# A change to a kernel

A Trainium2 kernel in Tile. Each change is traced through the code before it is run; then its result is given, and at the end why.

## The inputs

From the reference program:

~~~python
kernel_name = 'mk_hybrid_d1_jaxref_r8_f080b5'
_drawn_inputs = setup_inputs
def setup_inputs(seed: int=0):
    np.random.seed(seed)
    _w = jnp.asarray
    def _L0_attn_a_setup():
        import jax, jax.numpy as jnp
        import numpy as np
        EMB, KDIM, B, S = (128, 64, 8, 256)
        key = jax.random.key(seed)
        kx, kq, kk, kv1, kv2 = jax.random.split(key, 5)
        def xavier(k, shape):
            fan_in, fan_out = shape
            lim = (6.0 / (fan_in + fan_out)) ** 0.5
            return jax.random.uniform(k, shape, jnp.float32, -lim, lim)
        return {'x': jax.random.normal(kx, (B, S, EMB), jnp.float32), 'w_q': xavier(kq, (EMB, KDIM)), 'w_k': xavier(kk, (EMB, KDIM)), 'w_v1': xavier(kv1, (EMB, KDIM)), 'w_v2': xavier(kv2, (KDIM, EMB))}
    _L0_attn_a_in = _L0_attn_a_setup()
    def _L0_attn_b_setup():
        import math
        import jax, jax.numpy as jnp
        import numpy as np
        B, C, D = (4, 256, 128)
        DQ = DV = 64
        H = 16
        key = jax.random.key(seed)
        kx, kq, kk, kv, kw = jax.random.split(key, 5)
        x = jax.random.normal(kx, (B, C, D), dtype=jnp.float32)
        Q = jax.random.normal(kq, (DQ, D, H), dtype=jnp.float32) / math.sqrt(D)
        K = jax.random.normal(kk, (DQ, D, H), dtype=jnp.float32) / math.sqrt(D)
        V = jax.random.normal(kv, (DV, D, H), dtype=jnp.float32) / math.sqrt(D)
        W = jax.random.normal(kw, (D, DV, H), dtype=jnp.float32) / math.sqrt(DV)
        return {'x': x, 'Q': Q, 'K': K, 'V': V, 'W': W}
    _L0_attn_b_in = _L0_attn_b_setup()
    def _L0_ffn_setup():
        import jax, jax.numpy as jnp
        import numpy as np
        TOP_K = 2
        key = jax.random.key(seed)
        ks = jax.random.split(key, 5)
        B, S, D, H, E = (2, 256, 128, 352, 8)
        x = jax.random.normal(ks[0], (B, S, D), dtype=jnp.float32)
        Wg = jax.random.normal(ks[1], (E, D), dtype=jnp.float32) * 0.02
        W1 = jax.random.normal(ks[2], (E, H, D), dtype=jnp.float32) * 0.02
        W2 = jax.random.normal(ks[3], (E, H, D), dtype=jnp.float32) * 0.02
        W3 = jax.random.normal(ks[4], (E, D, H), dtype=jnp.float32) * 0.02
        return {'x': x, 'Wg': Wg, 'W1': W1, 'W2': W2, 'W3': W3}
    _L0_ffn_in = _L0_ffn_setup()
    _d = {'L0_attn_a_x': _L0_attn_a_in['x'], 'L0_attn_a_w_q': _L0_attn_a_in['w_q'], 'L0_attn_a_w_k': _L0_attn_a_in['w_k'], 'L0_attn_a_w_v1': _L0_attn_a_in['w_v1'], 'L0_attn_a_w_v2': _L0_attn_a_in['w_v2'], 'L0_attn_b_Q': _L0_attn_b_in['Q'], 'L0_attn_b_K': _L0_attn_b_in['K'], 'L0_attn_b_V': _L0_attn_b_in['V'], 'L0_attn_b_W': _L0_attn_b_in['W'], 'L0_ffn_Wg': _L0_ffn_in['Wg'], 'L0_ffn_W1': _L0_ffn_in['W1'], 'L0_ffn_W2': _L0_ffn_in['W2'], 'L0_ffn_W3': _L0_ffn_in['W3']}
    _x0 = _d['L0_attn_a_x']
    _d['L0_attn_a_x'] = jax.random.normal(jax.random.fold_in(jax.random.key(seed), 1), (8, 512, 128), dtype=_x0.dtype)
    del _x0
    return _d
def setup_inputs(seed=0):
    import zlib
    import numpy as np
    out = dict(_drawn_inputs(seed))
    spreads = {}
    factors = {'L0_attn_b_Q': 8.0,
     'L0_attn_b_K': 8.0,
     'L0_ffn_Wg': 7.452,
     'L0_ffn_W1': 6.702,
     'L0_ffn_W2': 6.659,
     'L0_ffn_W3': 6.679}
    for name, (base, spread) in spreads.items():
        noise = np.random.default_rng([zlib.crc32(name.encode()), seed]).standard_normal(out[name].shape)
        drawn = base * np.exp(spread * noise) if base else spread * noise
        out[name] = jnp.asarray(drawn.astype(out[name].dtype))
    for name, factor in factors.items():
        out[name] = (out[name] * factor).astype(out[name].dtype)
    return out
~~~

## The kernel

This version passes the check below.

~~~python
from contextlib import ExitStack
import concourse.bass as bass
import concourse.tile as tile
from concourse import bass_utils, mybir
from concourse.bass import ds
from concourse.masks import make_identity
from concourse._compat import with_exitstack
F32 = mybir.dt.float32
F32R = mybir.dt.float32r
BF16 = mybir.dt.bfloat16
I32 = mybir.dt.int32
U32 = mybir.dt.uint32
AF = mybir.ActivationFunctionType
ALU = mybir.AluOpType
AX = mybir.AxisListType
PSUM = bass.MemoryType.PSUM
DRAM = bass.MemoryType.DRAM
P = 128
NB, S, D = 8, 512, 128
NH, DH = 16, 64
E, HID = 8, 352
HID2 = 2 * HID
NEG = -1.0e30
HB = 4
HT = HB * S
HC = HT // P
NY = 6
YW = 4 * (D + 2)
MANUAL = None
NSLOT = 2 * HT // P + E - 1
XW = D + 2
@with_exitstack
def tile_block(
    ctx: ExitStack,
    tc: tile.TileContext,
    x: bass.AP,
    wqk_a: bass.AP,
    wv1t: bass.AP,
    wv2: bass.AP,
    qt: bass.AP,
    kt: bass.AP,
    vt: bass.AP,
    wt: bass.AP,
    wgt: bass.AP,
    w12t: bass.AP,
    w3t: bass.AP,
    out: bass.AP,
):
    nc = tc.nc
    cp = ctx.enter_context(tc.tile_pool(name="cp", bufs=1))
    xp = ctx.enter_context(tc.tile_pool(name="xp", bufs=1))
    ap = ctx.enter_context(tc.tile_pool(name="ap", bufs=2))
    mp = ctx.enter_context(tc.tile_pool(name="mp", bufs=2))
    sp = ctx.enter_context(tc.tile_pool(name="sp", bufs=4))
    pa = ctx.enter_context(tc.tile_pool(name="pa", bufs=3, space=PSUM))
    pt = ctx.enter_context(tc.tile_pool(name="pt", bufs=3, space=PSUM))
    py = ctx.enter_context(tc.tile_pool(name="py", bufs=1, space=PSUM))
    pd = ctx.enter_context(tc.tile_pool(name="pd", bufs=1, space=PSUM))
    dp = ctx.enter_context(tc.tile_pool(name="dp", bufs=1, space=DRAM))
    def psA(name):
        return pa.tile([P, 512], F32, tag="a", name=name)
    def psT(name):
        return pt.tile([P, 512], F32, tag="t", name=name)
    def psY(name):
        return py.tile([P, 512], F32, tag="y", name=name)
    xcur = []
    for b in range(NB):
        t = xp.tile([P, 4, D], F32, tag=f"x{b}", name=f"x{b}")
        eng = nc.sync if b % 2 == 0 else nc.scalar
        eng.dma_start(t, x[b * S : (b + 1) * S, :].rearrange("(c p) d -> p c d", p=P))
        xcur.append(t)
    ident = cp.tile([P, P], F32, name="ident")
    make_identity(nc, ident)
    identb = cp.tile([P, P], BF16, name="identb")
    nc.vector.tensor_copy(identb, ident)
    maskb = cp.tile([P, P], BF16, name="maskb")
    nc.gpsimd.memset(maskb, 0.0)
    nc.gpsimd.affine_select(
        out=maskb, in_=maskb, compare_op=ALU.is_ge, fill=NEG, base=0,
        pattern=[[-1, P]], channel_multiplier=1,
    )
    trib = cp.tile([P, P], BF16, name="trib")
    nc.gpsimd.memset(trib, 1.0)
    nc.gpsimd.affine_select(
        out=trib, in_=trib, compare_op=ALU.is_gt, fill=0.0, base=0,
        pattern=[[1, P]], channel_multiplier=-1,
    )
    onesb = cp.tile([P, P], BF16, name="onesb")
    nc.gpsimd.memset(onesb, 1.0)
    mhalf = cp.tile([P, 4], F32, name="mhalf")
    nc.gpsimd.memset(mhalf, -0.5)
    iota8 = cp.tile([P, HC, E], F32, name="iota8")
    nc.gpsimd.iota(iota8, pattern=[[0, HC], [1, E]], base=0, channel_multiplier=0,
                   allow_small_or_imprecise_dtypes=True)
    eden = cp.tile([P, 2, 32], F32, name="eden")
    nc.gpsimd.memset(eden, 0.0)
    nc.gpsimd.memset(eden[:, 0, :], 1.0)
    nc.gpsimd.memset(eden[:, 0, 1:2], 0.0)
    nc.gpsimd.memset(eden[:, 0, 3:4], 0.0)
    nc.gpsimd.memset(eden[:, 1, 1:2], 1.0)
    nc.gpsimd.memset(eden[:, 1, 3:4], 1.0)
    sel = cp.tile([P, 4, P], F32R, name="sel")
    for p in range(4):
        for u in range(2):
            h = 2 * p + u
            r = 32 * (h % 4) + h // 4
            nc.vector.tensor_add(sel[:, p, u * 64 : u * 64 + 64],
                                 ident[:, r : r + 1].to_broadcast([P, 64]),
                                 ident[:, r + 2 : r + 3].to_broadcast([P, 64]))
    def split(hi, lo, src):
        nc.vector.tensor_copy(hi, src)
        nc.vector.tensor_sub(lo, src, hi.bitcast(F32))
    wa_hi = cp.tile([P, P], F32R, name="wa_hi")
    wa_lo = cp.tile([P, P], F32R, name="wa_lo")
    wa = ap.tile([P, 1280], F32, tag="pe", bufs=3, name="wa")
    nc.sync.dma_start(wa[:, 0:P], wqk_a)
    split(wa_hi, wa_lo, wa[:, 0:P])
    wv1s = cp.tile([DH, D], F32, name="wv1s")
    nc.scalar.dma_start(wv1s, wv1t)
    wv2s = cp.tile([DH, D], F32, name="wv2s")
    nc.scalar.dma_start(wv2s, wv2)
    wv = cp.tile([P, D], F32, name="wv")
    pwv = psA("pwv")
    nc.tensor.matmul(pwv[:, 0:D], wv1s, wv2s, start=True, stop=True)
    nc.vector.tensor_copy(wv, pwv[:, 0:D])
    wg = cp.tile([P, E], F32, name="wg")
    nc.sync.dma_start(wg, wgt)
    zed = ap.tile([P, 1280], F32, tag="pe", bufs=3, name="zed")
    nc.gpsimd.memset(zed, 0.0)
    xs_d, ys_d = [], []
    for u in range(2):
        t = dp.tile([NSLOT * P, XW], F32, name=f"xs{u}")
        for s0 in range(0, NSLOT, 9):
            n = min(9, NSLOT - s0)
            nc.scalar.dma_start(
                t[s0 * P : (s0 + n) * P, :].rearrange("(c p) d -> p c d", p=P),
                zed[:, 0 : n * XW].rearrange("p (c d) -> p c d", d=XW))
        xs_d.append(t)
        ys_d.append(dp.tile([2 * HT + NSLOT * P, D], F32, name=f"ys{u}"))
    ipos = cp.tile([P, NSLOT], F32, name="ipos")
    nc.gpsimd.iota(ipos, pattern=[[P, NSLOT]], base=0, channel_multiplier=1,
                   allow_small_or_imprecise_dtypes=True)
    idc = cp.tile([P, HC, 2], F32, name="idc")
    nc.gpsimd.iota(idc, pattern=[[2 * P, HC], [1, 2]], base=0, channel_multiplier=2,
                   allow_small_or_imprecise_dtypes=True)
    w12_hi = cp.tile([P, E, HID2], F32R, name="w12_hi")
    w12_lo = cp.tile([P, E, HID2], F32R, name="w12_lo")
    w3 = cp.tile([P, E, 3, D], F32, name="w3")
    wq_hi = cp.tile([P, NH * DH], F32R, name="wq_hi")
    wq_lo = cp.tile([P, NH * DH], F32R, name="wq_lo")
    wk_hi = cp.tile([P, NH * DH], F32R, name="wk_hi")
    wk_lo = cp.tile([P, NH * DH], F32R, name="wk_lo")
    wvb_hi = cp.tile([P, NH * DH], F32R, name="wvb_hi")
    wvb_lo = cp.tile([P, NH * DH], F32R, name="wvb_lo")
    wo = cp.tile([P, 8, D], F32, name="wo")
    def load_w12(e):
        st = ap.tile([P, 1280], F32, tag="pe", bufs=3, name=f"st12_{e}")
        nc.sync.dma_start(st[:, 0:HID2], w12t[:, e, :])
        split(w12_hi[:, e, :], w12_lo[:, e, :], st[:, 0:HID2])
    def load_w3():
        nc.gpsimd.memset(w3[0:32, :, 2, :], 0.0)
        for c in range(2):
            nc.sync.dma_start(w3[:, :, c, :], w3t[c * P : (c + 1) * P, :, :])
        nc.sync.dma_start(w3[32:P, :, 2, :], w3t[2 * P : HID, :, :])
    def load_b():
        for j, (hi, lo, src) in enumerate(((wq_hi, wq_lo, qt), (wk_hi, wk_lo, kt), (wvb_hi, wvb_lo, vt))):
            for k in range(2):
                st = ap.tile([P, 1280], F32, tag="pe", bufs=3, name=f"stb_{j}_{k}")
                nc.sync.dma_start(st[:, 0:512], src[:, k * 512 : (k + 1) * 512])
                split(hi[:, k * 512 : (k + 1) * 512], lo[:, k * 512 : (k + 1) * 512], st[:, 0:512])
        nc.sync.dma_start(wo, wt.rearrange("(p r) d -> r p d", r=P))
    def merge(*lists):
        keyed = []
        for n, l in enumerate(lists):
            for k, f in enumerate(l):
                keyed.append(((k + 0.5) / len(l), n, f))
        keyed.sort(key=lambda z: z[:2])
        return [z[2] for z in keyed]
    def run(tasks):
        for f in tasks:
            f()
    def ln_stats(b, st, tagn):
        xt = xcur[b]
        stt = sp.tile([P, 4, 6], F32, tag="st", name=f"st_{tagn}", bufs=2)
        mv = sp.tile([P, 4, 2], F32, tag="mv", name=f"mv_{tagn}", bufs=2)
        for c in range(4):
            nc.vector.bn_stats(stt[:, c, :], xt[:, c, :])
            nc.vector.bn_aggr(mv[:, c, :], stt[:, c, :])
        ve = sp.tile([P, 4], F32, tag="ve", name=f"ve_{tagn}", bufs=2)
        nc.vector.tensor_scalar(ve, mv[:, :, 1], 1e-5, None, op0=ALU.add)
        nc.gpsimd.tensor_tensor(st[:, :, 1], ve, mhalf, op=ALU.pow)
        nc.vector.scalar_tensor_tensor(st[:, :, 0], mv[:, :, 0], -1.0, st[:, :, 1],
                                       op0=ALU.mult, op1=ALU.mult)
    def layernorm(b, tagn, st=None):
        if st is None:
            st = sp.tile([P, 4, 2], F32, tag="ls", name=f"ls_{tagn}", bufs=2)
        ln_stats(b, st, tagn)
        xn = ap.tile([P, 4, D], F32, tag="xn", bufs=1, name=f"xn_{tagn}")
        for c in range(4):
            nc.scalar.activation(xn[:, c, :], xcur[b][:, c, :], AF.Identity,
                                 bias=st[:, c, 0:1], scale=st[:, c, 1:2])
        return xn
    def xT_of(xn, tagn, want32):
        px = psA(f"px_{tagn}")
        for c in range(4):
            nc.tensor.transpose(px[:, c * P : (c + 1) * P], xn[:, c, :], ident)
        x32 = None
        if want32:
            x32 = ap.tile([P, S], F32, tag="xT32", bufs=2, name=f"xT32_{tagn}")
            nc.scalar.copy(x32, px)
        return px, x32
    def xT_split(px, tagn):
        xhi = ap.tile([P, S], F32R, tag="xThi", name=f"xThi_{tagn}")
        xlo = ap.tile([P, S], F32R, tag="xTlo", name=f"xTlo_{tagn}")
        nc.scalar.copy(xhi, px)
        nc.vector.tensor_sub(xlo, px, xhi.bitcast(F32))
        return xhi, xlo
    rt = cp.tile([P, S], F32, name="rt")
    nc.vector.tensor_copy(rt, zed[:, 0:S])
    NR = 4
    R1, R2, L1, L2 = [], [], [], []
    for i in range(NR):
        R1.append(cp.tile([P, S], F32R, name=f"R1_{i}"))
        R2.append(cp.tile([P, S], F32R, name=f"R2_{i}"))
        L1.append(cp.tile([P, S], F32R, name=f"L1_{i}"))
        L2.append(cp.tile([P, S], F32R, name=f"L2_{i}"))
        nc.vector.tensor_copy(R2[i][64:P, :], zed[64:P, 0:S])
        nc.vector.tensor_copy(L2[i][64:P, :], zed[64:P, 0:S])
        nc.vector.tensor_scalar(L2[i][64:65, :], zed[64:65, 0:S], 1.0, None, op0=ALU.add)
    def put_q(i, ps, r):
        nc.scalar.copy(R1[i][0:64, :], ps[r : r + 64, :])
        nc.vector.tensor_sub(R1[i][64:P, :], ps[r : r + 64, :], R1[i][0:64, :].bitcast(F32))
        nc.sync.dma_start(R2[i][0:64, :].bitcast(F32), R1[i][0:64, :].bitcast(F32))
    def put_k(i, ps, r):
        nc.scalar.copy(L1[i][0:64, :], ps[r : r + 64, :])
        if i % 2 == 0:
            nc.scalar.copy(L1[i][64:P, :], ps[r : r + 64, :])
        else:
            nc.sync.dma_start(L1[i][64:P, :].bitcast(F32), L1[i][0:64, :].bitcast(F32))
        nc.vector.tensor_sub(L2[i][0:64, :], ps[r : r + 64, :], L1[i][0:64, :].bitcast(F32))
    def max_tasks(i, nm, tagn):
        r1, l1 = R1[i], L1[i]
        def block(q):
            n = (q + 1) * P
            p1 = psA(f"s{q}_{tagn}")
            nc.tensor.matmul(p1[:, 0 : max(n, 256)], r1[:, q * P : q * P + P], l1[:, 0 : max(n, 256)],
                             start=True, stop=False)
            nc.tensor.matmul(p1[:, n - P : n], identb, maskb, start=False, stop=True)
            nc.vector.tensor_reduce(nm[:, q : q + 1], p1[:, 0:n], axis=AX.X, op=ALU.max,
                                    negate=True)
        return [lambda q=q: block(q) for q in range(4)]
    def put_max(ids, nm, tagn):
        n = 4 * len(ids)
        pm = psA(f"pm_{tagn}")
        nc.tensor.transpose(pm[0:n, 0:P], nm[:, 0:n], ident)
        mt = sp.tile([4, P], F32R, tag="mt", name=f"mt_{tagn}", bufs=1)
        nc.scalar.copy(mt[0:n, :], pm[0:n, 0:P])
        for j, i in enumerate(ids):
            nc.sync.dma_start(R2[i][64:65, :].rearrange("a (c t) -> a c t", c=4).bitcast(F32),
                              mt[4 * j : 4 * j + 4, :].bitcast(F32))
    OFF = (0, 512, 1024, 896)
    def exp_tasks(i, scale, pe, tagn):
        r1, r2, l1, l2 = R1[i], R2[i], L1[i], L2[i]
        def part(dst, blocks):
            ps = psT(f"sT{dst}_{tagn}")
            for c, q0, o in blocks:
                n = S - q0
                nc.tensor.matmul(ps[:, o : o + n], l1[:, c * P : c * P + P], r1[:, q0:S],
                                 start=True, stop=False)
                nc.tensor.matmul(ps[:, o : o + n], l2[:, c * P : c * P + P], r2[:, q0:S],
                                 start=False, stop=True)
            n = 384 if dst else 512
            o = P if dst == 896 else 0
            nc.scalar.activation(pe[:, dst : dst + n], ps[:, o : o + n], AF.Exp, scale=scale)
        return [lambda: part(0, ((0, 0, 0),)), lambda: part(512, ((1, 128, 0),)),
                lambda: part(896, ((3, 256, 0), (2, 256, 256)))]
    def causal(out_, in_, blocks=1):
        pat = [[1, P]] if blocks == 1 else [[0, blocks], [1, P]]
        nc.gpsimd.affine_select(out=out_, in_=in_, compare_op=ALU.is_ge, fill=0.0, base=0,
                                pattern=pat, channel_multiplier=-1)
    def mask_exps(pe):
        d = pe[:, 0:1024].rearrange("p (a n) -> p a n", n=512)[:, :, 0:P]
        causal(d, d, 2)
        causal(pe[:, 1024:1152], pe[:, 1024:1152])
        causal(pe[:, 896:1024], pe[:, 896:1024])
    ast = {}
    def a_norm(b):
        ast["xn", b] = layernorm(b, f"a{b}")
    def a_xt(b):
        px, x32 = xT_of(ast.pop(("xn", b)), f"a{b}", True)
        ast["x", b] = (x32,) + xT_split(px, f"a{b}")
    def a_proj(b):
        i = b % NR
        x32, xhi, xlo = ast.pop(("x", b))
        pp = psT(f"pqk_{b}")
        nc.tensor.matmul(pp, wa_hi, xhi, start=True, stop=False)
        nc.tensor.matmul(pp, wa_hi, xlo, start=False, stop=False)
        nc.tensor.matmul(pp, wa_lo, xhi, start=False, stop=True)
        put_q(i, pp, 0)
        put_k(i, pp, 64)
        pv = psA(f"pva_{b}")
        for c in range(4):
            nc.tensor.matmul(pv[:, c * P : (c + 1) * P], x32[:, c * P : (c + 1) * P], wv,
                             start=True, stop=True)
        va = ap.tile([P, YW], F32, tag="yr", name=f"va_{b}", bufs=NY).rearrange("p (c n) -> p c n", c=4)
        nc.gpsimd.memset(va[:, :, D : D + 1], 1.0)
        nc.scalar.copy(va[:, :, 0:D], pv.rearrange("p (c d) -> p c d", c=4))
        ast["v", b] = va
    def a_max(b):
        i = b % NR
        nm = sp.tile([P, 8], F32, tag="nm", name=f"nma_{b}")
        run(max_tasks(i, nm, f"a{b}"))
        put_max((i,), nm, f"a{b}")
    def a_exp(b):
        i = b % NR
        pe = ap.tile([P, 1280], F32, tag="pe", bufs=3, name=f"pea_{b}")
        run(exp_tasks(i, DH ** -0.5, pe, f"a{b}"))
        mask_exps(pe)
        ast["pe", b] = pe
    def a_out(b):
        pe = ast.pop(("pe", b))
        va = ast.pop(("v", b))
        xnew = xcur[b]
        for g in range(2):
            pz = psY(f"pza_{b}_{g}")
            pz3 = pz[:, 0:258].rearrange("p (q n) -> p q n", q=2)
            for j in range(2):
                q = 2 * g + j
                for c in range(q + 1):
                    o = OFF[c] + (q - c) * P
                    nc.tensor.matmul(pz3[:, j, :], pe[:, o : o + P], va[:, c, 0 : D + 1],
                                     start=(c == 0), stop=(c == q))
            rd = sp.tile([P, 2], F32, tag="rd", name=f"rda_{b}_{g}")
            nc.vector.reciprocal(rd, pz3[:, :, D])
            for j in range(2):
                q = 2 * g + j
                nc.vector.scalar_tensor_tensor(xnew[:, q, :], pz3[:, j, 0:D], rd[:, j : j + 1],
                                               xnew[:, q, :], op0=ALU.mult, op1=ALU.add)
    bst = {}
    st_half = [dict(), dict()]
    def norm_tasks(u, k, tagn):
        s = st_half[u]
        def f0():
            if k == 0:
                s["st"] = mp.tile([P, HC, 2], F32, tag="lsh", name=f"lsh_{tagn}")
                s["mx"] = mp.tile([P, HC, 8], F32, tag="mx", bufs=1, name=f"mx_{tagn}")
                s["mi"] = mp.tile([P, HC, 8], U32, tag="mi", bufs=1, name=f"mi_{tagn}")
            s["xn", k] = layernorm(u * HB + k, f"{tagn}_{k}", s["st"][:, 4 * k : 4 * k + 4, :])
        def f1():
            s["x32", k] = xT_of(s.pop(("xn", k)), f"{tagn}_{k}", True)[1]
        def f2():
            x32 = s.pop(("x32", k))
            pg = psA(f"pg_{tagn}_{k}")
            for c in range(4):
                nc.tensor.matmul(pg[:, c * E : (c + 1) * E], x32[:, c * P : (c + 1) * P], wg,
                                 start=True, stop=True)
            sc = sp.tile([P, 4, E], F32, tag="sc", name=f"sc_{tagn}_{k}")
            nc.vector.tensor_copy(sc, pg[:, 0 : 4 * E].rearrange("p (c e) -> p c e", e=E))
            for c in range(4):
                nc.vector.max(s["mx"][:, k * 4 + c, :], sc[:, c, :])
                nc.vector.max_index(s["mi"][:, k * 4 + c, :], s["mx"][:, k * 4 + c, :], sc[:, c, :])
        return [f0, f1, f2]
    def moe_route(u, tagn):
        s = st_half[u]
        mf = mp.tile([P, HC, 2], F32, tag="mf", name=f"mf_{tagn}")
        nc.vector.tensor_copy(mf, s["mi"][:, :, 0:2])
        oh = []
        for j in range(2):
            t = mp.tile([P, HC, E], F32, tag=f"oh{j}", name=f"oh{j}_{tagn}", bufs=1)
            nc.vector.tensor_tensor(t, iota8, mf[:, :, j : j + 1].to_broadcast([P, HC, E]),
                                    op=ALU.is_equal)
            oh.append(t)
        ob = mp.tile([P, HC, E], BF16, tag="ob", name=f"ob_{tagn}", bufs=1)
        nc.vector.tensor_add(ob, oh[0], oh[1])
        pr = psA(f"pr_{tagn}")
        obf = ob.rearrange("p c e -> p (c e)")
        nc.tensor.matmul(pr[:, 0 : HC * E], trib, obf, start=True, stop=True)
        nc.tensor.matmul(pr[:, HC * E : 2 * HC * E], onesb, obf, start=True, stop=True)
        tot = pr[:, HC * E : 2 * HC * E].rearrange("p (c e) -> p c e", e=E)
        a = mp.tile([P, HC + 1, E], F32, tag="sa", name=f"sa_{tagn}", bufs=1)
        bt = mp.tile([P, HC + 1, E], F32, tag="sb", name=f"sb_{tagn}", bufs=1)
        nc.vector.memset(a[:, 0:1, :], 0.0)
        nc.vector.memset(bt[:, 0:1, :], 0.0)
        nc.vector.tensor_copy(a[:, 1:, :], tot)
        d = 1
        cur, nxt = a, bt
        while d < HC:
            nc.vector.tensor_copy(nxt[:, 1 : 1 + d, :], cur[:, 1 : 1 + d, :])
            nc.vector.tensor_add(nxt[:, 1 + d :, :], cur[:, 1 + d :, :], cur[:, 1 : 1 + HC - d, :])
            cur, nxt = nxt, cur
            d *= 2
        ci = sp.tile([P, E], I32, tag="ci", name=f"ci_{tagn}")
        nc.vector.tensor_scalar(ci, cur[:, HC, :], float(P - 1), None, op0=ALU.add)
        cs = sp.tile([P, E], I32, tag="cs", name=f"cs_{tagn}")
        nc.vector.tensor_scalar(cs, ci, 7, 7, op0=ALU.arith_shift_right, op1=ALU.logical_shift_left)
        base = sp.tile([P, E + 1], F32, tag="base", name=f"base_{tagn}")
        nc.vector.memset(base[:, 0:1], 0.0)
        nc.vector.tensor_copy(base[:, 1:], cs)
        b2 = sp.tile([P, E + 1], F32, tag="base2", name=f"base2_{tagn}")
        nc.vector.memset(b2[:, 0:1], 0.0)
        bc, bn = base, b2
        d = 1
        while d < E:
            nc.vector.tensor_copy(bn[:, 1 : 1 + d], bc[:, 1 : 1 + d])
            nc.vector.tensor_add(bn[:, 1 + d :], bc[:, 1 + d :], bc[:, 1 : 1 + E - d])
            bc, bn = bn, bc
            d *= 2
        pos = nxt[:, 0:HC, :]
        nc.vector.tensor_add(pos, pr[:, 0 : HC * E].rearrange("p (c e) -> p c e", e=E), cur[:, 0:HC, :])
        nc.vector.tensor_add(pos, pos, bc[:, 0:E].unsqueeze(1).to_broadcast([P, HC, E]))
        s["pos"] = []
        for j in range(2):
            nc.vector.tensor_mul(oh[j], oh[j], pos)
            pf = sp.tile([P, HC], F32, tag="pf", name=f"pf{j}_{tagn}")
            nc.vector.reduce_sum(pf, oh[j], axis=AX.X)
            pi = mp.tile([P, HC], I32, tag=f"pi{j}", name=f"pi{j}_{tagn}")
            nc.vector.tensor_copy(pi, pf)
            s["pos"].append(pi)
        end = sp.tile([P, E], F32, tag="end", name=f"end_{tagn}")
        nc.vector.tensor_add(end, bc[:, 0:E], cur[:, HC, :])
        geb = ap.tile([P, S], F32, tag="sm", name=f"geb_{tagn}", bufs=2)[:, 0 : NSLOT * E].rearrange(
            "p (s e) -> p s e", e=E)
        gee = ap.tile([P, S], F32, tag="sm", name=f"gee_{tagn}", bufs=2)[:, 0 : NSLOT * E].rearrange(
            "p (s e) -> p s e", e=E)
        ip = ipos.unsqueeze(2).to_broadcast([P, NSLOT, E])
        nc.vector.tensor_tensor(geb, ip, bc[:, 0:E].unsqueeze(1).to_broadcast([P, NSLOT, E]), op=ALU.is_ge)
        sf = sp.tile([1, NSLOT], F32, tag="sf", name=f"sf_{tagn}", bufs=1)
        nc.vector.reduce_sum(sf, geb[0:1, :, 1:E], axis=AX.X)
        si = mp.tile([1, NSLOT], I32, tag="si", name=f"si_{tagn}")
        nc.vector.tensor_copy(si, sf)
        s["slot"] = si
        nc.vector.tensor_tensor(gee, ip, end.unsqueeze(1).to_broadcast([P, NSLOT, E]), op=ALU.is_lt)
        nc.vector.tensor_mul(gee, gee, geb)
        va = mp.tile([P, NSLOT], F32, tag="va", name=f"va_{tagn}")
        nc.vector.reduce_sum(va, gee, axis=AX.X)
        tr = mp.tile([P, NSLOT], F32, tag="tr", name=f"tr_{tagn}")
        nc.vector.tensor_scalar(tr, ipos, float(2 * HT), None, op0=ALU.add)
        tv = mp.tile([P, NSLOT], F32, tag="tv", name=f"tv_{tagn}", bufs=1)
        nc.vector.tensor_mul(tv, tr, va)
        nc.vector.tensor_sub(tr, tr, tv)
        s["va"], s["tr"] = va, tr
    def moe_scatter(u, c, tagn):
        s = st_half[u]
        g = f"sc_{tagn}"
        if c % 2 == 0:
            s["xs"] = ap.tile([P, YW], F32, tag="yr", bufs=NY, name=f"xs_{tagn}_{c}").rearrange(
                "p (c j n) -> p c j n", c=2, j=2)
        xs = s["xs"][:, c % 2, :, :]
        b, c4 = u * HB + c // 4, c % 4
        nc.scalar.activation(xs[:, :, 0:D], xcur[b][:, c4, :].unsqueeze(1).to_broadcast([P, 2, D]),
                             AF.Identity, bias=s["st"][:, c, 0:1], scale=s["st"][:, c, 1:2])
        nc.vector.tensor_copy(xs[:, :, D], idc[:, c, :])
        nc.vector.tensor_copy(xs[:, :, D + 1], s["mx"][:, c, 0:2])
        for j in range(2):
            ins = nc.gpsimd.indirect_dma_start(
                xs_d[u][:, :], bass.IndirectOffsetOnAxis(ap=s["pos"][j][:, c : c + 1], axis=0),
                xs[:, j, :], None)
            if c or j:
                tc.declare_no_dep(ins.ins, group=g, reason="every row is written once")
            tc.add_to_no_dep_group(g, ins.ins)
    def slot_load(u, k, tagn):
        s = st_half[u]
        xb = sp.tile([P, XW], F32, tag="xb", bufs=5, name=f"xb_{tagn}_{k}")
        nc.sync.dma_start(xb, xs_d[u][k * P : (k + 1) * P, :])
        s["xb", k] = xb
    def slot_t(u, k, tagn):
        s = st_half[u]
        xb = s["xb", k]
        px = psA(f"pxs_{tagn}_{k}")
        nc.tensor.transpose(px[:, 0:P], xb[:, 0:D], ident)
        ii = sp.tile([P, 1], I32, tag="ii", bufs=5, name=f"ii_{tagn}_{k}")
        nc.vector.scalar_tensor_tensor(ii, xb[:, D : D + 1], s["va"][:, k : k + 1], s["tr"][:, k : k + 1],
                                       op0=ALU.mult, op1=ALU.add)
        s["ii", k] = ii
        xh = ap.tile([P, S], F32R, tag="xThi", name=f"xh_{tagn}_{k}")[:, 0:P]
        xl = ap.tile([P, S], F32R, tag="xTlo", name=f"xl_{tagn}_{k}")[:, 0:P]
        nc.scalar.copy(xh, px[:, 0:P])
        nc.vector.tensor_sub(xl, px[:, 0:P], xh.bitcast(F32))
        s["xhl", k] = (xh, xl)
    def slot_h(u, k, tagn):
        s = st_half[u]
        xh, xl = s.pop(("xhl", k))
        e = nc.tensor.value_load(s["slot"][0:1, k : k + 1], min_val=0, max_val=E - 1)
        s["e", k] = e
        pg = psT(f"pgt_{tagn}_{k}")
        pu = psT(f"pup_{tagn}_{k}")
        for ps, o in ((pg, 0), (pu, HID)):
            nc.tensor.matmul(ps[:, 0:HID], xh, w12_hi[:, ds(e, 1), o : o + HID], start=True, stop=False)
            nc.tensor.matmul(ps[:, 0:HID], xh, w12_lo[:, ds(e, 1), o : o + HID], start=False, stop=False)
        for ps, o in ((pg, 0), (pu, HID)):
            nc.tensor.matmul(ps[:, 0:HID], xl, w12_hi[:, ds(e, 1), o : o + HID], start=False, stop=True)
        hh = ap.tile([P, 1280], F32, tag="pe", name=f"hh_{tagn}_{k}", bufs=3)
        sg = hh[:, 0:HID]
        nc.scalar.activation(sg, pg[:, 0:HID], AF.Silu)
        ac = hh[:, HID:HID2]
        nc.vector.tensor_mul(ac, pu[:, 0:HID], sg)
        s["ac", k] = hh
    def slot_y(u, k, tagn):
        s = st_half[u]
        hh = s.pop(("ac", k))
        ac = hh[:, HID:HID2]
        e = s.pop(("e", k))
        pc = psA(f"pac_{tagn}_{k}")
        for c, o in enumerate((0, P, HID - P)):
            nc.tensor.transpose(pc[:, c * P : (c + 1) * P], ac[:, o : o + P], ident)
        at = hh[:, 768 : 768 + 3 * P].rearrange("p (c t) -> p c t", c=3)
        if k % 2 == 0:
            nc.scalar.copy(hh[:, 768 : 768 + 3 * P], pc[:, 0 : 3 * P])
        else:
            nc.vector.tensor_copy(hh[:, 768 : 768 + 3 * P], pc[:, 0 : 3 * P])
        yy = psY(f"pys_{tagn}_{k}")
        for c in range(3):
            nc.tensor.matmul(yy[:, 0:D], at[:, c, :], w3[:, ds(e, 1), c, :],
                             start=(c == 0), stop=(c == 2))
        yb = ap.tile([P, S], F32, tag="sm", name=f"yb_{tagn}_{k}", bufs=2)[:, 0:D]
        w = s.pop(("xb", k))[:, D + 1 : D + 2]
        if k % 2 == 0:
            nc.vector.tensor_scalar(yb, yy[:, 0:D], w, None, op0=ALU.mult)
        else:
            nc.scalar.activation(yb, yy[:, 0:D], AF.Copy, scale=w)
        ins = nc.gpsimd.indirect_dma_start(
            ys_d[u][:, :], bass.IndirectOffsetOnAxis(ap=s.pop(("ii", k)), axis=0), yb, None)
        g = f"sy_{tagn}"
        if k:
            tc.declare_no_dep(ins.ins, group=g, reason="every row is written once")
        tc.add_to_no_dep_group(g, ins.ins)
    def slot_steps(u, tagn):
        n = NSLOT
        steps = []
        for k in range(n + 4):
            def f(k=k):
                if k < n:
                    slot_load(u, k, tagn)
                if 2 <= k < n + 2:
                    slot_t(u, k - 2, tagn)
                if 3 <= k < n + 3:
                    slot_h(u, k - 3, tagn)
                if 4 <= k:
                    slot_y(u, k - 4, tagn)
            steps.append(f)
        return steps
    def combine_tasks(u, tagn, last=False):
        s = st_half[u]
        def load(k):
            yy = ap.tile([P, 1280], F32, tag="pe", bufs=3, name=f"yy_{tagn}_{k}")[:, 0:1024].rearrange(
                "p (c j d) -> p c j d", c=4, j=2)
            nc.sync.dma_start(yy, ys_d[u][2 * k * S : 2 * (k + 1) * S, :].rearrange(
                "(c p j) d -> p c j d", p=P, j=2))
            s["yy", k] = yy
        def add(k):
            yy = s.pop(("yy", k))
            b = u * HB + k
            for j in range(2):
                nc.vector.tensor_add(xcur[b], xcur[b], yy[:, :, j, :])
            if last:
                nc.sync.dma_start(out[b * S : (b + 1) * S, :].rearrange("(c p) d -> p c d", p=P), xcur[b])
        tasks = []
        for k in range(HB + 1):
            if k < HB:
                tasks.append(lambda k=k: load(k))
            if k:
                tasks.append(lambda k=k: add(k - 1))
        return tasks
    def route_tasks(u, tagn):
        return [lambda: moe_route(u, tagn)] + [lambda c=c: moe_scatter(u, c, tagn) for c in range(HC)]
    def b_norm0(b):
        bst["xn", b] = layernorm(b, f"b{b}")
    def b_norm(b):
        px, _ = xT_of(bst.pop(("xn", b)), f"b{b}", False)
        bst["x", b] = xT_split(px, f"b{b}")
    def b_v(b, qr):
        xhi, xlo = bst["x", b]
        v = ap.tile([P, 4, 256], F32, tag="vb", name=f"vb_{b}_{qr}", bufs=2)
        sl = slice(qr * 256, qr * 256 + 256)
        for c2 in range(2):
            pv = psA(f"pvb_{b}_{qr}_{c2}")
            for c in range(2):
                cs = slice((2 * c2 + c) * P, (2 * c2 + c + 1) * P)
                po = pv[:, c * 256 : c * 256 + 256]
                nc.tensor.matmul(po, xhi[:, cs], wvb_hi[:, sl], start=True, stop=False)
                nc.tensor.matmul(po, xhi[:, cs], wvb_lo[:, sl], start=False, stop=False)
                nc.tensor.matmul(po, xlo[:, cs], wvb_hi[:, sl], start=False, stop=True)
            nc.scalar.copy(v[:, 2 * c2 : 2 * c2 + 2, :], pv.rearrange("p (c n) -> p c n", c=2))
        bst["v", b, qr] = v
    def proj_tasks(t):
        b, p = divmod(t, 8)
        xhi, xlo = bst["x", b]
        cs = slice(p * P, (p + 1) * P)
        def f(hi, lo, put):
            ps = psA(f"pj_{t}_{put.__name__}")
            nc.tensor.matmul(ps, hi[:, cs], xhi, start=True, stop=False)
            nc.tensor.matmul(ps, hi[:, cs], xlo, start=False, stop=False)
            nc.tensor.matmul(ps, lo[:, cs], xhi, start=False, stop=True)
            for u in range(2):
                put((2 * t + u) % NR, ps, u * 64)
        return [lambda: f(wq_hi, wq_lo, put_q), lambda: f(wk_hi, wk_lo, put_k)]
    def b_max_tasks(t, u):
        nm = sp.tile([P, 8], F32, tag="nm", name=f"nmb_{t}_{u}")
        i = (2 * t + u) % NR
        return max_tasks(i, nm, f"b{t}_{u}") + [lambda: put_max((i,), nm, f"b{t}_{u}")]
    def b_exp_tasks(t, u):
        pe = ap.tile([P, 1280], F32, tag="pe", bufs=3, name=f"peb_{t}_{u}")
        tasks = exp_tasks((2 * t + u) % NR, 1.0 / 128.0, pe, f"b{t}_{u}")
        def fin():
            s = ap.tile([P, S], F32, tag="sm", name=f"sm_{t}_{u}", bufs=2)
            causal(s[:, 0:P], pe[:, 0:P])
            mask_exps(pe)
            nc.gpsimd.tensor_add(s[:, 128:512], pe[:, 128:512], pe[:, 512:896])
            nc.gpsimd.tensor_add(s[:, 256:512], s[:, 256:512], pe[:, 1024:1280])
            nc.gpsimd.tensor_add(s[:, 384:512], s[:, 384:512], pe[:, 896:1024])
            bst["pe", t, u] = (pe, s)
        return tasks + [fin]
    def pv_tasks(t):
        b, p = divmod(t, 8)
        yp = {}
        def pv(c):
            v = bst["v", b, p // 2]
            if c == 0:
                yp[0] = psY(f"yp_{t}")
            n = S - c * P
            for u in range(2):
                vs = v[:, c, (p % 2) * P + u * 64 : (p % 2) * P + u * 64 + 64]
                nc.tensor.matmul(yp[0][u * 64 : u * 64 + 64, c * P : S], vs,
                                 bst["pe", t, u][0][:, OFF[c] : OFF[c] + n],
                                 start=(c == 0), stop=(c == 3))
        def den():
            yr = ap.tile([P, YW], F32, tag="yr", name=f"yr_{t}", bufs=NY)[:, 0:S]
            nc.scalar.copy(yr, yp[0])
            bst["yr", t] = yr
            if p % 4 == 0:
                bst["den"] = pd.tile([P, 512], F32, tag="d", name=f"den_{t}")
            for u in range(2):
                h = 2 * (p % 4) + u
                r, j = 32 * (h % 4), h // 4
                nc.tensor.matmul(bst["den"][r : r + 32, :], eden[:, j, :], bst["pe", t, u][1],
                                 start=(j == 0), stop=(j == 1))
            del bst["pe", t, 0], bst["pe", t, 1]
        return [lambda: pv(0), lambda: pv(1), lambda: pv(2), lambda: pv(3), den]
    def out_rec(t):
        dt = ap.tile([P, S], F32, tag="xT32", name=f"dt_{t}", bufs=2)
        nc.vector.transpose(dt, bst.pop("den"))
        rc = sp.tile([P, 16, 2], F32, tag="rc", name=f"rc_{t}", bufs=1)
        nc.vector.reciprocal(rc, dt.rearrange("p (a b) -> p a b", b=32)[:, :, 0:2])
        r3 = rt.rearrange("p (a b) -> p a b", b=32)
        rh = sp.tile([P, 16, 2], F32R, tag="rh", name=f"rh_{t}", bufs=1)
        nc.vector.tensor_copy(rh, rc)
        nc.vector.tensor_copy(r3[:, :, 0:2], rh.bitcast(F32))
        nc.vector.tensor_sub(r3[:, :, 2:4], rc, rh.bitcast(F32))
        rf = ap.tile([P, S], F32, tag="xT32", name=f"rf_{t}", bufs=2)
        nc.vector.transpose(rf, rt)
        rr = ap.tile([P, S], F32R, tag="rl", name=f"rr_{t}", bufs=1)
        nc.scalar.copy(rr, rf)
        bst["r"] = rr
    def out_norm(k):
        pb = psA(f"pb_{k}")
        nc.tensor.matmul(pb, sel[:, k % 4, :], bst["r"], start=True, stop=True)
        nc.vector.tensor_mul(bst["yr", k], bst["yr", k], pb)
    def out_z(t, c):
        if c == 0:
            bst["pz"] = psY(f"pz_{t}")
        pz = bst["pz"]
        for k in range(t - 3, t + 1):
            nc.tensor.matmul(pz[:, c * D : (c + 1) * D], bst["yr", k][:, c * P : (c + 1) * P],
                             wo[:, k % 8, :], start=(k == t - 3), stop=(k == t))
        if c == 3:
            xt = xcur[t // 8].rearrange("p c d -> p (c d)")
            nc.vector.scalar_tensor_tensor(xt, pz, 1.0 / 16.0, xt, op0=ALU.mult, op1=ALU.add)
    NT = NB * 8
    def b_step(t, side):
        no = [lambda: None] * 5
        e0 = b_exp_tasks(t, 0) if 0 <= t < NT else no
        e1 = b_exp_tasks(t, 1) if 0 <= t < NT else no
        m0 = b_max_tasks(t + 1, 0) if 0 <= t + 1 < NT else no
        m1 = b_max_tasks(t + 1, 1) if 0 <= t + 1 < NT else no
        v = pv_tasks(t - 1) if 0 <= t - 1 < NT else no
        run(merge(e0, m0[:4] + m1[:4]))
        run([m0[4], m1[4]])
        run(merge(e1, v + side))
        if 0 <= t + 2 < NT:
            run(proj_tasks(t + 2))
        if 0 <= t - 1 < NT:
            if (t - 1) % 2 == 1 and t + 3 < NT:
                b_v((t + 3) // 8, (t + 3) % 8 // 2)
            if (t - 1) % 4 == 3:
                out_rec(t - 1)
        if (t + 2) % 8 == 4 and (t + 2) // 8 + 1 < NB:
            b_norm0((t + 2) // 8 + 1)
        if (t + 2) % 8 == 5 and (t + 2) // 8 + 1 < NB:
            b_norm((t + 2) // 8 + 1)
    later = []
    for t in range(NB + 4):
        for f, b in ((a_out, t - 4), (a_exp, t - 3), (a_max, t - 2), (a_proj, t - 1)):
            if 0 <= b < NB:
                f(b)
        if t < NB:
            a_norm(t)
            a_xt(t)
        if t == 1:
            load_b()
        if 2 <= t < 6:
            load_w12(2 * (t - 2))
            load_w12(2 * (t - 2) + 1)
        if t == 4:
            load_w3()
        run(later)
        later = []
        if 4 <= t < 4 + HB:
            run(norm_tasks(0, t - 4, "m0"))
        if t == 4 + HB - 1:
            later = route_tasks(0, "m0")
    run(later)
    n1 = [norm_tasks(1, k, "m1") for k in range(HB)]
    run(merge(slot_steps(0, "m0"), sum(n1, []) + route_tasks(1, "m1")))
    start = combine_tasks(0, "m0") + [lambda: b_norm0(0), lambda: b_norm(0), lambda: b_v(0, 0),
                                      lambda: b_v(0, 1)]
    run(merge(slot_steps(1, "m1"), start))
    run(proj_tasks(0))
    later = combine_tasks(1, "m1")
    n0 = slot_steps(0, "n0")
    for t in range(-1, NT + 3):
        side = []
        if t >= 0:
            side += later[:1]
            del later[:1]
        d = t - 1
        if d >= 4 and d % 4 == 0 and d - 1 < NT:
            side += [lambda k=k: out_norm(k) for k in range(d - 4, d)]
        if d >= 5 and d % 4 == 1 and d - 2 < NT:
            side += [lambda c=c, k=d - 2: out_z(k, c) for c in range(4)]
        if d >= 8 and d % 8 == 3 and d - 3 < NT + 8:
            k = d // 8 - 1
            if k < NB - 1:
                later += norm_tasks(k // HB, k % HB, f"n{k // HB}")
            if k == HB - 1:
                later += route_tasks(0, "n0")
        if t >= NT:
            for _ in range(2):
                side.append(n0.pop(0))
        b_step(t, side)
    run(merge(n0, norm_tasks(1, HB - 1, "n1") + route_tasks(1, "n1")))
    run(merge(slot_steps(1, "n1"), combine_tasks(0, "n0", True)))
    run(combine_tasks(1, "n1", True))
def kernel(L0_attn_a_x, L0_attn_a_w_q, L0_attn_a_w_k, L0_attn_a_w_v1, L0_attn_a_w_v2,
           L0_attn_b_Q, L0_attn_b_K, L0_attn_b_V, L0_attn_b_W,
           L0_ffn_Wg, L0_ffn_W1, L0_ffn_W2, L0_ffn_W3):
    import numpy as np
    import concourse.bacc as _bacc
    import concourse.tile as _tile
    from concourse import mybir as _mybir
    from concourse.bass_utils import run_bass_kernel_spmd as _run
    c = np.ascontiguousarray
    laid = {
        "x": c(np.reshape(L0_attn_a_x, (NB * S, D))),
        "wqk_a": c(np.concatenate([L0_attn_a_w_q, L0_attn_a_w_k], axis=1)),
        "wv1t": c(np.transpose(L0_attn_a_w_v1)),
        "wv2": c(L0_attn_a_w_v2),
        "qt": c(np.transpose(L0_attn_b_Q, (1, 2, 0)).reshape(D, NH * DH)),
        "kt": c(np.transpose(L0_attn_b_K, (1, 2, 0)).reshape(D, NH * DH)),
        "vt": c(np.transpose(L0_attn_b_V, (1, 2, 0)).reshape(D, NH * DH)),
        "wt": c(np.transpose(L0_attn_b_W, (2, 1, 0)).reshape(NH * DH, D)),
        "wgt": c(np.transpose(L0_ffn_Wg)),
        "w12t": c(np.concatenate([np.transpose(L0_ffn_W1, (2, 0, 1)),
                                  np.transpose(L0_ffn_W2, (2, 0, 1))], axis=2)),
        "w3t": c(np.transpose(L0_ffn_W3, (2, 0, 1))),
    }
    nc = _bacc.Bacc("TRN2", target_bir_lowering=False, num_devices=1)
    arrays, args = {}, []
    for name, a in laid.items():
        arrays[f"in_{name}_dram"] = a
        args.append(nc.dram_tensor(f"in_{name}_dram", a.shape, _mybir.dt.from_np(a.dtype),
                                   kind="ExternalInput").ap())
    args.append(nc.dram_tensor("out_0_dram", (NB * S, D), _mybir.dt.from_np(np.dtype("float32")),
                               kind="ExternalOutput").ap())
    with _tile.TileContext(nc) as tc:
        tile_block(tc, *args)
    r = _run(nc, [arrays], core_ids=[0])
    return np.reshape(r.results[0]["out_0_dram"], (NB, S, D))
~~~

## The check

Each version is built for the chip and then run in the instruction-level simulator with its race detector on. The run must end, and the outputs must be finite and agree with the reference within bounds. A version can fail by a data race, a semaphore race, a deadlock, NaN or inf, wrong values, a read of memory that it has not written, or a refusal by the build. The simulator fills memory that was never written with NaN and refuses most reads of bytes that still belong to an earlier tile. Tile gives a tile its slot at its first write; tiles of one tag take their slots in the order in which the code first writes them, while other ready work may be reordered; a deadlock over slots is found when the kernel is built.

## Change 1, to the kernel above

~~~diff
--- before.py
+++ after.py
@@ -29,6 +29,7 @@
 MANUAL = None
 NSLOT = 2 * HT // P + E - 1
 XW = D + 2
+SH = (0.95, 0.6, 0.95, 0.6)
 @with_exitstack
 def tile_block(
     ctx: ExitStack,
@@ -66,8 +67,7 @@
     xcur = []
     for b in range(NB):
         t = xp.tile([P, 4, D], F32, tag=f"x{b}", name=f"x{b}")
-        eng = nc.sync if b % 2 == 0 else nc.scalar
-        eng.dma_start(t, x[b * S : (b + 1) * S, :].rearrange("(c p) d -> p c d", p=P))
+        nc.sync.dma_start(t, x[b * S : (b + 1) * S, :].rearrange("(c p) d -> p c d", p=P))
         xcur.append(t)
     ident = cp.tile([P, P], F32, name="ident")
     make_identity(nc, ident)
@@ -109,16 +109,16 @@
                                  ident[:, r + 2 : r + 3].to_broadcast([P, 64]))
     def split(hi, lo, src):
         nc.vector.tensor_copy(hi, src)
-        nc.vector.tensor_sub(lo, src, hi.bitcast(F32))
+        nc.gpsimd.tensor_sub(lo, src, hi.bitcast(F32))
     wa_hi = cp.tile([P, P], F32R, name="wa_hi")
     wa_lo = cp.tile([P, P], F32R, name="wa_lo")
     wa = ap.tile([P, 1280], F32, tag="pe", bufs=3, name="wa")
     nc.sync.dma_start(wa[:, 0:P], wqk_a)
     split(wa_hi, wa_lo, wa[:, 0:P])
     wv1s = cp.tile([DH, D], F32, name="wv1s")
-    nc.scalar.dma_start(wv1s, wv1t)
+    nc.sync.dma_start(wv1s, wv1t)
     wv2s = cp.tile([DH, D], F32, name="wv2s")
-    nc.scalar.dma_start(wv2s, wv2)
+    nc.sync.dma_start(wv2s, wv2)
     wv = cp.tile([P, D], F32, name="wv")
     pwv = psA("pwv")
     nc.tensor.matmul(pwv[:, 0:D], wv1s, wv2s, start=True, stop=True)
@@ -132,7 +132,7 @@
         t = dp.tile([NSLOT * P, XW], F32, name=f"xs{u}")
         for s0 in range(0, NSLOT, 9):
             n = min(9, NSLOT - s0)
-            nc.scalar.dma_start(
+            nc.sync.dma_start(
                 t[s0 * P : (s0 + n) * P, :].rearrange("(c p) d -> p c d", p=P),
                 zed[:, 0 : n * XW].rearrange("p (c d) -> p c d", d=XW))
         xs_d.append(t)
@@ -176,6 +176,9 @@
                 keyed.append(((k + 0.5) / len(l), n, f))
         keyed.sort(key=lambda z: z[:2])
         return [z[2] for z in keyed]
+    def front(main, side, share):
+        n = max(1, int(len(main) * share))
+        return merge(main[:n], side) + main[n:]
     def run(tasks):
         for f in tasks:
             f()
@@ -216,7 +219,7 @@
         nc.vector.tensor_sub(xlo, px, xhi.bitcast(F32))
         return xhi, xlo
     rt = cp.tile([P, S], F32, name="rt")
-    nc.vector.tensor_copy(rt, zed[:, 0:S])
+    nc.gpsimd.memset(rt, 0.0)
     NR = 4
     R1, R2, L1, L2 = [], [], [], []
     for i in range(NR):
@@ -224,9 +227,9 @@
         R2.append(cp.tile([P, S], F32R, name=f"R2_{i}"))
         L1.append(cp.tile([P, S], F32R, name=f"L1_{i}"))
         L2.append(cp.tile([P, S], F32R, name=f"L2_{i}"))
-        nc.vector.tensor_copy(R2[i][64:P, :], zed[64:P, 0:S])
-        nc.vector.tensor_copy(L2[i][64:P, :], zed[64:P, 0:S])
-        nc.vector.tensor_scalar(L2[i][64:65, :], zed[64:65, 0:S], 1.0, None, op0=ALU.add)
+        for t in (R2[i], L2[i]):
+            nc.gpsimd.memset(t[64:P, :].bitcast(F32), 0.0)
+        nc.gpsimd.memset(L2[i][64:65, :].bitcast(F32), 1.0)
     def put_q(i, ps, r):
         nc.scalar.copy(R1[i][0:64, :], ps[r : r + 64, :])
         nc.vector.tensor_sub(R1[i][64:P, :], ps[r : r + 64, :], R1[i][0:64, :].bitcast(F32))
@@ -512,7 +515,10 @@
         for c in range(3):
             nc.tensor.matmul(yy[:, 0:D], at[:, c, :], w3[:, ds(e, 1), c, :],
                              start=(c == 0), stop=(c == 2))
-        yb = ap.tile([P, S], F32, tag="sm", name=f"yb_{tagn}_{k}", bufs=2)[:, 0:D]
+        if k % 8 == 0:
+            s["yb"] = ap.tile([P, 4, 256], F32, tag="vb", name=f"yb_{tagn}_{k}", bufs=2).rearrange(
+                "p c n -> p (c n)")
+        yb = s["yb"][:, (k % 8) * D : (k % 8 + 1) * D]
         w = s.pop(("xb", k))[:, D + 1 : D + 2]
         if k % 2 == 0:
             nc.vector.tensor_scalar(yb, yy[:, 0:D], w, None, op0=ALU.mult)
@@ -707,13 +713,15 @@
         if 4 <= t < 4 + HB:
             run(norm_tasks(0, t - 4, "m0"))
         if t == 4 + HB - 1:
-            later = route_tasks(0, "m0")
-    run(later)
+            r0 = route_tasks(0, "m0")
+            run(r0[:1])
+        if t >= 4 + HB:
+            run(r0[1 + 4 * (t - 8) : 5 + 4 * (t - 8)])
     n1 = [norm_tasks(1, k, "m1") for k in range(HB)]
-    run(merge(slot_steps(0, "m0"), sum(n1, []) + route_tasks(1, "m1")))
+    run(front(slot_steps(0, "m0"), sum(n1, []) + route_tasks(1, "m1"), SH[0]))
     start = combine_tasks(0, "m0") + [lambda: b_norm0(0), lambda: b_norm(0), lambda: b_v(0, 0),
                                       lambda: b_v(0, 1)]
-    run(merge(slot_steps(1, "m1"), start))
+    run(front(slot_steps(1, "m1"), start, SH[1]))
     run(proj_tasks(0))
     later = combine_tasks(1, "m1")
     n0 = slot_steps(0, "n0")
@@ -737,8 +745,8 @@
             for _ in range(2):
                 side.append(n0.pop(0))
         b_step(t, side)
-    run(merge(n0, norm_tasks(1, HB - 1, "n1") + route_tasks(1, "n1")))
-    run(merge(slot_steps(1, "n1"), combine_tasks(0, "n0", True)))
+    run(front(n0, norm_tasks(1, HB - 1, "n1") + route_tasks(1, "n1"), SH[2]))
+    run(front(slot_steps(1, "n1"), combine_tasks(0, "n0", True), SH[3]))
     run(combine_tasks(1, "n1", True))
 def kernel(L0_attn_a_x, L0_attn_a_w_q, L0_attn_a_w_k, L0_attn_a_w_v1, L0_attn_a_w_v2,
            L0_attn_b_Q, L0_attn_b_K, L0_attn_b_V, L0_attn_b_W,
~~~

### Trace

**Step 1. Hunks in order.**
- `SH = (0.95, 0.6, 0.95, 0.6)`: four shares for later interleavings.
- Input loads of `x{b}` for odd `b`, of `wv1s`, `wv2s` and the zero fill of `xs_d` move from `nc.scalar` to `nc.sync`.
- `split`: the `lo` subtraction moves to gpsimd; it touches the `w*_lo` tiles and the staging tiles of tag "pe".
- `front(main, side, share)`: merges `side` into the first part of `main`, then appends the rest.
- `rt`, `R2[i]`, `L2[i]` constants: gpsimd memsets replace vector copies.
- `slot_y`: `yb` leaves tag "sm" and becomes a slice of a `[P, 4, 256]` tile of tag "vb" (bufs=2), one tile per eight slots.
- Phase A loop: `route_tasks(0, "m0")` is spread over t=7 to 11.
- Four `merge` calls become `front` calls.

**Step 2. Queue moves.** Does any transfer lose an ordering? All are plain copies with the same tiles at both ends; Tile derives the waits from tile accesses. The zero fill of `xs_d[u]` and the later scatter into `xs_d[u]` still share a tracked DRAM tile. Nothing depends on the issuing queue.

**Step 3. `split` on gpsimd.** Is either operand in PSUM, which the Trainium skill's PSUM page forbids to GpSimd? The callers pass `wa[:, 0:P]`, `st[:, 0:HID2]` and `st[:, 0:512]`, all from pool `ap` in SBUF. `hi` and `lo` come from `cp`, also SBUF. `xT_split`, which reads `px` in PSUM, has its own vector subtraction and is unchanged. Legal.

**Step 4. Constant memsets.** Who writes each byte before its first read? `R2[i][64:P]` and `L2[i][64:P]` get 0.0, then `L2[i][64:65]` gets 1.0 after the wider zero write to the same tile. `put_k` writes `L2[i][0:64]` and `put_q` writes `R2[i][0:64]`; row 64 of `R2` is later written by `put_max`. The loop name `t` is rebound, but every later use of `t` is bound again by its own loop, parameter or assignment. `rt` gets zeros over its whole `[P, S]`. Same bytes and values as before.

**Step 5. Route in the A loop.** Are all sixteen scatters run, after their inputs? `route_tasks` returns 1 + HC = 17 tasks. At t=7 `norm_tasks(0, 3)` runs and then `r0[:1]`, so `mx`, `mi` and `st` are complete. At t=8, 9, 10, 11 the slices are 1:5, 5:9, 9:13, 13:17. All are covered. The scatters read `xcur[0..3]`, whose `a_out` ran at t=4 to 7. `xs` tiles of tag "yr" (six buffers) stand beside at most three live `va` tiles. `later` stays empty, so the retained `run(later)` does nothing.

**Step 6. Shape and indices of the new `yb`.** `[P, 4, 256]` flattens to 1024 columns; `(k % 8) * D` runs from 0 to 896, with end 1024. NSLOT = 32 + 7 = 39, so tiles begin at k = 0, 8, 16, 24, 32; the last covers k = 32 to 38. `s["yb"]` is set at k=0 before use. Each slice is written before its scatter reads it. Bounds are good.

**Step 7. Who else holds tag "vb"?** `b_v` creates `v = ap.tile([P, 4, 256], F32, tag="vb", ... bufs=2)` and keeps it in `bst["v", b, qr]` until `pv_tasks` reads it through `bst["v", b, p // 2]`. So `v(0,0)` lives through pv of t=0 and t=1, which run in `b_step(1)` and `b_step(2)`. `v(0,1)` lives through pv of t=2 and 3. Is any `yb` tile first written after both of these are taken and before the b steps?

**Step 8. The m1 interleave, with numbers.** `slot_steps(1, "m1")` has 39 + 4 = 43 steps. `front` takes n = int(43 × 0.6) = 25. `start` has 8 combine tasks (four loads, four adds) plus `b_norm0`, `b_norm`, `b_v(0,0)`, `b_v(0,1)`: 12 items.

`b_v(0,0)` is item 10, with key 10.5/12 = 0.875. Main step j has key (j+0.5)/25; step 21 gives 0.86 and step 22 gives 0.90. So `b_v(0,0)` follows step 21. `b_v(0,1)` has key 0.958, after step 23 (0.94) and before step 24 (0.98).

Step j runs `slot_y(j - 4)`. The `yb` tiles therefore start at step 4 (k=0), 12 (k=8), 20 (k=16), 28 (k=24) and 36 (k=32). The order of first writes in "vb" is:
Y0, Y8, Y16, v(0,0), v(0,1), Y24, Y32, then later `v` tiles.

**Step 9. Slots.** Y16 takes one slot and v(0,0) takes the other once Y8 is finished. v(0,1) waits until Y16 is done, which is after slot 23's scatter at step 27. During that wait `pvb_0_1_0` and `pvb_0_1_1` may hold two of the three "a" banks; whether the remaining one suffices need not be decided. After that v(0,0) and v(0,1) own both slots. Y24, written by `nc.vector.tensor_scalar(yb, yy[:, 0:D], w, ...)` for k=24, needs one of them to be released.

**Step 10. Can v(0,0) be released first by reordering?** Its release needs the pv matmuls of t=0 and t=1. These write `yp[0] = psY(f"yp_{t}")`, tag "y" in pool `py` with `bufs=1`. In code order `pys_m1_24` precedes `yp_0` in that tag. `pys_m1_24` is read by exactly the `tensor_scalar` that writes Y24, so its bank is held, or still to be taken, until Y24 has a slot. The cycle is:
- the write of Y24 waits for the release of v(0,0);
- that release waits for the pv matmuls into `yp_0`;
- `yp_0` waits for the only "y" bank, behind `pys_m1_24`;
- `pys_m1_24` is released only by the write of Y24.

v(0,1) as the alternative slot needs `yp_2`, which is further along the same tag. No reordering of other work opens this, since order within a tag is fixed by the code.

**Step 11. Remaining places.** In the m0 merge, `front` takes 40 of 43 steps, and the side list holds no "vb" user. At the n0 pops (t=64 to 66) two steps run per t. The first `slot_y(0)` comes at step 4, at t=66, after the last pv at t=64, so the `v` tiles are free. The n1 merge has no `b_v`. Only the m1 merge mixes the two users.

**Step 12. Weighing.** The operand changes close. The shared tag "vb" with two buffers, combined with the share 0.6, places v(0,0) and v(0,1) before Y24 and makes a circular wait through the single "y" bank. It holds on every schedule and concerns slots, so the forecast is that the build reports a deadlock before any value is computed.

Verdict before the run: it deadlocks (chance of passing: 4 in 100).

### Result

The version deadlocked.

~~~text
DeadlockException: Deadlock detected!
Tile sa_n1_15609 (needed by I-15611, InstMemset from kernel.py::385) is waiting for a slot of tag 'sa' of pool 'mp' (bufs=1); all of that tag's slots are held by sa_n0_11509.
Tile sb_n1_15610 (needed by I-15612, InstMemset from kernel.py::386) is waiting for a slot of tag 'sb' of pool 'mp' (bufs=1); all of that tag's slots are held by sb_n0_11510.
Tile tr_n1_15662 (needed by I-15663, InstTensorScalarPtr from kernel.py::440) is waiting for a slot of tag 'tr' of pool 'mp' (bufs=2); all of that tag's slots are held by tr_m1_2370, tr_n0_11562.
Tile xn_b2_7021 (needed by I-7022, InstActivation from kernel.py::203) is waiting for a slot of tag 'xn' of pool 'ap' (bufs=1); all of that tag's slots are held by xn_b1_5844.
Tile xb_m1_29_4806 (needed by I-4807, InstDMACopy from kernel.py::467) is waiting for a slot of tag 'xb' of pool 'sp' (bufs=5); all of that tag's slots are held by xb_m1_24_4590, xb_m1_25_4633, xb_m1_26_4676, xb_m1_27_4719, xb_m1_28_4762.
Tile yb_m1_24_4801 (needed by I-4802, InstTensorScalarPtr from kernel.py::524) is waiting for a slot of tag 'vb' of pool 'ap' (bufs=2); all of that tag's slots are held by vb_0_0_4470, vb_0_1_4573.
Tile pys_m1_25_4841 (needed by I-4842, InstMatmult from kernel.py::516) is waiting for a slot of tag 'y' of pool 'py' (bufs=1); all of that tag's slots are held by pys_m1_24_4797.
Tile hh_m1_28_4919 (needed by I-4920, InstActivation from kernel.py::497) is waiting for a slot of tag 'pe' of pool 'ap' (bufs=3); all of that tag's slots are held by hh_m1_25_4789, hh_m1_26_4833, hh_m1_27_4876.
If the tiles on a line above must be live at the same time, raise bufs= for their tag or give some of them another tag.
  line 782, in kernel: with _tile.TileContext(nc) as tc:
~~~

## Trying a fix

Steps 8 to 10 found this fault. The message shows `yb_m1_24_4801` refused a "vb" slot by `vb_0_0_4470` and `vb_0_1_4573`, with `pys_m1_24_4797` holding "y". Both `b_v` calls must follow the last m1 `yb`; running them after `front` keeps the share and packed stores.

~~~diff
--- before.py
+++ after.py
@@ -720,7 +720,8 @@
     n1 = [norm_tasks(1, k, "m1") for k in range(HB)]
     run(front(slot_steps(0, "m0"), sum(n1, []) + route_tasks(1, "m1"), SH[0]))
-    start = combine_tasks(0, "m0") + [lambda: b_norm0(0), lambda: b_norm(0), lambda: b_v(0, 0),
-                                      lambda: b_v(0, 1)]
+    start = combine_tasks(0, "m0") + [lambda: b_norm0(0), lambda: b_norm(0)]
     run(front(slot_steps(1, "m1"), start, SH[1]))
+    b_v(0, 0)
+    b_v(0, 1)
     run(proj_tasks(0))
     later = combine_tasks(1, "m1")
~~~

In "vb" the order becomes Y0, Y8, Y16, Y24, Y32, v(0,0), v(0,1), so no m1 slot waits for attention work, and both `v` tiles precede their pv matmuls. No space is added. `b_norm(0)` now follows step 23, with its `xThi` and `xTlo` tiles leaving one buffer each for later slots; each of those ends with its own matmuls. The remaining risk is a value or race fault in the gpsimd lines that the deadlock hid; it looks small. Chance of passing: 87 in 100.

The patched version passed the check.

The pass confirms that moving both `b_v` calls behind the m1 slots removes the deadlock, and shows that no second fault was hidden from this check; the patched version was not run on a chip. The patch cures the fault for the check. It gives up the placing of the two V projections among the m1 slot steps and keeps the rest of the change. The try says that both `b_v` calls must follow the last m1 `yb`, which is stricter than the slots ask. With only v(0,0) left in its place, Y24 and Y32 could still take the other slot in turn, and only v(0,1) would have to come after Y32; that order was not run. No other printed merge mixes `b_v` with `slot_y`.

## Why change 1 failed

The rule that decides is stated with the check: tiles of one tag are first written in code order. It fixes the order in the shared tag and in the single "y" bank alike, so reordering other work cannot help. Before the change, `yb` used tag "sm", which no `b_v` tile uses, and `merge` over all 43 steps put the `b_v` items later, after steps 37 and 40.

On a chip. The build stops while the instructions are being ordered, so no program exists and nothing reaches a chip.

The trace in hindsight. The forecast was right. Step 10 decided it, by joining the two-slot "vb" tag to the single "y" bank. Steps 6 and 8 hold on recount: the tile starts, the 25 merged steps and the keys 0.875 and 0.958.

Step 9 left open whether one remaining "a" bank suffices; the message lists no tile of tag 'a' and shows `vb_0_1` already in its slot, so it did. Step 11 cleared the other merges, and the patched version keeps those unchanged and passes.

To carry over. When a tile is moved to a tag that another stage already uses, write out the first writes of that tag in code order across every interleave of the two stages. Then check that, wherever a tile waits for a slot, some holder can be released without anything that itself waits for the blocked write, such as a slot of another tag that stands behind it.
